# Semaphore clearing split into two barriers per image, with the output store and the K duplication left in flight into the next attention phase

A Trainium2 kernel in raw Bass, reviewed for correctness before it was run.

## The reference

~~~python
import numpy as np
import jax
import jax.numpy as jnp
def _softmax(x, axis=-1):
    return jax.nn.softmax(x, axis=axis)
def _gelu(x):
    return jax.nn.gelu(x, approximate=True)
def _silu(x):
    return jax.nn.silu(x)
def _sigmoid(x):
    return jax.nn.sigmoid(x)
def _layernorm(x, axis=-1, eps=1e-5):
    m = jnp.mean(x, axis=axis, keepdims=True)
    v = jnp.var(x, axis=axis, keepdims=True)
    return (x - m) / jnp.sqrt(v + eps)
def _scatter_add(tgt, idx, src, axis=0):
    return tgt.at[idx].add(src)
def _segment_sum(src, seg, n):
    return jax.ops.segment_sum(src, seg, n)
kernel_name = 'mk_metaformer_d1_conv_nchw512_c7bd1d'
def setup_inputs(seed: int = 0):
    np.random.seed(seed)
    _w = jnp.asarray
    def _rec_inputs():
        import jax
        import jax.numpy as jnp
        _gk = jax.random.key(seed)
        x = -0.0002928 + 1 * jax.random.normal(jax.random.fold_in(_gk, 1), (8, 512, 32, 32), jnp.float32)
        return x
    x = _rec_inputs()
    def _L0_conv_setup():
        import jax, jax.numpy as jnp
        import numpy as np
        C = 512
        NUM_HEADS = 8
        HEAD_DIM = C // NUM_HEADS
        if __name__ == '__main__':
            o = reference(**setup_inputs())
            print(o.shape)
        key = jax.random.key(seed)
        ks = jax.random.split(key, 9)
        s = 1.0 / np.sqrt(C)
        x = jax.random.normal(ks[0], (8, C, 32, 32), dtype=jnp.float32)
        Wq = jax.random.uniform(ks[1], (C, C), jnp.float32, -s, s)
        bq = jax.random.uniform(ks[2], (C,), jnp.float32, -s, s)
        Wk = jax.random.uniform(ks[3], (C, C), jnp.float32, -s, s)
        bk = jax.random.uniform(ks[4], (C,), jnp.float32, -s, s)
        Wv = jax.random.uniform(ks[5], (C, C), jnp.float32, -s, s)
        bv = jax.random.uniform(ks[6], (C,), jnp.float32, -s, s)
        Wo = jax.random.uniform(ks[7], (C, C), jnp.float32, -s, s)
        bo = jax.random.uniform(ks[8], (C,), jnp.float32, -s, s)
        return {'x': x, 'Wq': Wq, 'bq': bq, 'Wk': Wk, 'bk': bk, 'Wv': Wv, 'bv': bv, 'Wo': Wo, 'bo': bo}
    _L0_conv_all = _L0_conv_setup()
    _L0_conv_in = {k: v for k, v in _L0_conv_all.items() if k in ('Wq', 'bq', 'Wk', 'bk', 'Wv', 'bv', 'Wo', 'bo', )}
    del _L0_conv_all
    def _L0_ffn_setup():
        import jax, jax.numpy as jnp
        import numpy as np
        MARK_AX, OP_ADD, OP_SUB = (0, 1, 2)
        ALU_LO, ALU_HI = (16, 32)
        AX_CARRY_LO, AX_CARRY_HI = (48, 64)
        OPCODE_BASE = 80
        OUTPUT_LO, OUTPUT_HI, CARRY = (128, 144, 160)
        NIB_A, NIB_B, OP_START = (0, 1, 10)
        RESULT, CARRY_OUT = (100, 101)
        GE_POS, GE_DIM = (8, 160)
        OPC_ADD, OPC_SUB = (25, 26)
        B, S, D = (8, 4096, 512)
        def _decode_nibble(x, base):
            return jnp.argmax(x[..., base:base + 16] > 0.5, axis=-1).astype(x.dtype)
        def _pipeline(h, W, b):
            for i in range(3):
                h = jnp.einsum('bspd,od->bspo', h, W[i]) + b[i]
                if i < 2:
                    h = jax.nn.relu(h)
            return h
        key = jax.random.key(seed)
        kx, k1, k2, k3, k4 = jax.random.split(key, 5)
        x_bd = jax.random.uniform(kx, (B, S, D), dtype=jnp.float32)
        Wa = jax.random.normal(k1, (3, GE_DIM, GE_DIM), dtype=jnp.float32) * 0.05
        ba = jax.random.normal(k2, (3, GE_DIM), dtype=jnp.float32) * 0.05
        Ws = jax.random.normal(k3, (3, GE_DIM, GE_DIM), dtype=jnp.float32) * 0.05
        bs = jax.random.normal(k4, (3, GE_DIM), dtype=jnp.float32) * 0.05
        return {'x_bd': x_bd, 'Wa': Wa, 'ba': ba, 'Ws': Ws, 'bs': bs}
    _L0_ffn_all = _L0_ffn_setup()
    _L0_ffn_in = {k: v for k, v in _L0_ffn_all.items() if k in ('Wa', 'ba', 'Ws', 'bs', )}
    del _L0_ffn_all
    return {
        "x": x,
        "L0_conv_Wq": _L0_conv_in["Wq"],
        "L0_conv_bq": _L0_conv_in["bq"],
        "L0_conv_Wk": _L0_conv_in["Wk"],
        "L0_conv_bk": _L0_conv_in["bk"],
        "L0_conv_Wv": _L0_conv_in["Wv"],
        "L0_conv_bv": _L0_conv_in["bv"],
        "L0_conv_Wo": _L0_conv_in["Wo"],
        "L0_conv_bo": _L0_conv_in["bo"],
        "L0_ffn_Wa": _L0_ffn_in["Wa"],
        "L0_ffn_ba": _L0_ffn_in["ba"],
        "L0_ffn_Ws": _L0_ffn_in["Ws"],
        "L0_ffn_bs": _L0_ffn_in["bs"],
    }
def reference(x, L0_conv_Wq, L0_conv_bq, L0_conv_Wk, L0_conv_bk, L0_conv_Wv, L0_conv_bv, L0_conv_Wo, L0_conv_bo, L0_ffn_Wa, L0_ffn_ba, L0_ffn_Ws, L0_ffn_bs):
    import jax
    import jax.numpy as jnp
    def _L0_conv_ref(x, Wq, bq, Wk, bk, Wv, bv, Wo, bo):
        import jax, jax.numpy as jnp
        import numpy as np
        C = 512
        NUM_HEADS = 8
        HEAD_DIM = C // NUM_HEADS
        if __name__ == '__main__':
            o = reference(**setup_inputs())
            print(o.shape)
        N, Cc, H, W = x.shape
        S = H * W
        xs = x.reshape(N, Cc, S).transpose(0, 2, 1)
        q = xs @ Wq.T + bq
        k = xs @ Wk.T + bk
        v = xs @ Wv.T + bv
        q = q.reshape(N, S, NUM_HEADS, HEAD_DIM).transpose(0, 2, 1, 3)
        k = k.reshape(N, S, NUM_HEADS, HEAD_DIM).transpose(0, 2, 1, 3)
        v = v.reshape(N, S, NUM_HEADS, HEAD_DIM).transpose(0, 2, 1, 3)
        energy = jnp.einsum('nhqd,nhkd->nhqk', q, k)
        attn = jax.nn.softmax(energy / np.sqrt(HEAD_DIM), axis=3)
        out = jnp.einsum('nhql,nhld->nhqd', attn, v)
        out = out.reshape(N, Cc, S) if False else out.reshape(N, -1, Cc)
        out = out @ Wo.T + bo
        return out.reshape(N, Cc, H, W)
    def _L0_ffn_ref(x_bd, Wa, ba, Ws, bs):
        import jax, jax.numpy as jnp
        import numpy as np
        MARK_AX, OP_ADD, OP_SUB = (0, 1, 2)
        ALU_LO, ALU_HI = (16, 32)
        AX_CARRY_LO, AX_CARRY_HI = (48, 64)
        OPCODE_BASE = 80
        OUTPUT_LO, OUTPUT_HI, CARRY = (128, 144, 160)
        NIB_A, NIB_B, OP_START = (0, 1, 10)
        RESULT, CARRY_OUT = (100, 101)
        GE_POS, GE_DIM = (8, 160)
        OPC_ADD, OPC_SUB = (25, 26)
        B, S, D = (8, 4096, 512)
        def _decode_nibble(x, base):
            return jnp.argmax(x[..., base:base + 16] > 0.5, axis=-1).astype(x.dtype)
        def _pipeline(h, W, b):
            for i in range(3):
                h = jnp.einsum('bspd,od->bspo', h, W[i]) + b[i]
                if i < 2:
                    h = jax.nn.relu(h)
            return h
        x = x_bd
        Bsz, seq, _ = x.shape
        x_ge = jnp.zeros((Bsz, seq, GE_POS, GE_DIM), dtype=x.dtype)
        x_ge = x_ge.at[..., 0, NIB_A].set(_decode_nibble(x, ALU_LO))
        x_ge = x_ge.at[..., 1, NIB_A].set(_decode_nibble(x, ALU_HI))
        x_ge = x_ge.at[..., 0, NIB_B].set(_decode_nibble(x, AX_CARRY_LO))
        x_ge = x_ge.at[..., 1, NIB_B].set(_decode_nibble(x, AX_CARRY_HI))
        x_ge = x_ge.at[..., :, OP_START + OPC_ADD].set(x[..., OPCODE_BASE + OPC_ADD][..., None])
        x_ge = x_ge.at[..., :, OP_START + OPC_SUB].set(x[..., OPCODE_BASE + OPC_SUB][..., None])
        mark = x[..., MARK_AX] > 0.5
        m_add = mark & (x[..., OP_ADD] > 0.5)
        m_sub = mark & ~(x[..., OP_ADD] > 0.5) & (x[..., OP_SUB] > 0.5)
        active = (m_add | m_sub).astype(x.dtype)
        y_add = _pipeline(x_ge, Wa, ba)
        y_sub = _pipeline(x_ge, Ws, bs)
        y = jnp.where(m_add[..., None, None], y_add, jnp.where(m_sub[..., None, None], y_sub, x_ge))
        res_lo = jnp.clip(jnp.round(y[..., 0, RESULT]), 0, 15).astype(jnp.int32)
        res_hi = jnp.clip(jnp.round(y[..., 1, RESULT]), 0, 15).astype(jnp.int32)
        oh_lo = jax.nn.one_hot(res_lo, 16, dtype=x.dtype) * active[..., None]
        oh_hi = jax.nn.one_hot(res_hi, 16, dtype=x.dtype) * active[..., None]
        carry = (jnp.round(y[..., 1, CARRY_OUT]) > 0.5).astype(x.dtype) * active
        out = x
        out = out.at[..., OUTPUT_LO:OUTPUT_LO + 16].add(2.0 * oh_lo)
        out = out.at[..., OUTPUT_HI:OUTPUT_HI + 16].add(2.0 * oh_hi)
        out = out.at[..., CARRY].add(carry)
        return out
    def _gn(v, G=32, eps=1e-5):
        B_, C_, H_, W_ = v.shape
        g = v.reshape(B_, G, C_ // G, H_, W_)
        m = jnp.mean(g, axis=(2, 3, 4), keepdims=True)
        s = jnp.var(g, axis=(2, 3, 4), keepdims=True)
        return ((g - m) / jnp.sqrt(s + eps)).reshape(v.shape)
    def _ln_c(v, eps=1e-6):
        m = jnp.mean(v, axis=1, keepdims=True)
        s = jnp.var(v, axis=1, keepdims=True)
        return (v - m) / jnp.sqrt(s + eps)
    def _ln_t(v, eps=1e-5):
        m = jnp.mean(v, axis=-1, keepdims=True)
        s = jnp.var(v, axis=-1, keepdims=True)
        return (v - m) / jnp.sqrt(s + eps)
    def _to_tokens(v):
        B_, C_, H_, W_ = v.shape
        return v.reshape(B_, C_, H_ * W_).transpose(0, 2, 1)
    def _from_tokens(t, like):
        B_, C_, H_, W_ = like.shape
        return t.transpose(0, 2, 1).reshape(B_, C_, H_, W_)
    x = x + _L0_conv_ref(_ln_c(x), L0_conv_Wq, L0_conv_bq, L0_conv_Wk, L0_conv_bk, L0_conv_Wv, L0_conv_bv, L0_conv_Wo, L0_conv_bo)
    t = _to_tokens(x)
    t = t + _L0_ffn_ref(_ln_t(t), L0_ffn_Wa, L0_ffn_ba, L0_ffn_Ws, L0_ffn_bs)
    x = _from_tokens(t, x)
    return x
_drawn_inputs = setup_inputs
def setup_inputs(seed=0):
    import zlib
    import numpy as np
    out = dict(_drawn_inputs(seed))
    spreads = {}
    factors = {'L0_conv_Wq': 8.0,
     'L0_conv_bq': 8.0,
     'L0_conv_Wk': 8.0,
     'L0_conv_bk': 64.0,
     'L0_conv_Wv': 4.654,
     'L0_conv_bv': 3.855,
     'L0_conv_Wo': 2.982,
     'L0_conv_bo': 12.14}
    for name, (base, spread) in spreads.items():
        noise = np.random.default_rng([zlib.crc32(name.encode()), seed]).standard_normal(out[name].shape)
        drawn = base * np.exp(spread * noise) if base else spread * noise
        out[name] = jnp.asarray(drawn.astype(out[name].dtype))
    for name, factor in factors.items():
        out[name] = (out[name] * factor).astype(out[name].dtype)
    return out
~~~

## The kernel before

This version passed the check below.

Parts that the change does not touch are left out, as marked.

~~~python
from contextlib import ExitStack
import concourse.bass as bass
from concourse import mybir
ALU = mybir.AluOpType
ACT = mybir.ActivationFunctionType
AX = mybir.AxisListType
F32 = mybir.dt.float32
F32R = mybir.dt.float32r
P = 128
N_IMG, C, HW = 8, 512, 1024
HEADS = 8
D = C // HEADS
CT = C // P
ST = HW // P
NCH = HW // 512
STEPS = HEADS * ST
GE = 160
TAIL = GE - P
SEL = 112
NF = 32
ROUND = 12582912.0
QSCALE = 1.0 / 8.0
def f32(ap):
    return ap.bitcast(F32)
def build(nc, x, wqk, bqk, wv, wo, bv, bo_rep, w0, w0mask, w1, w2, ident_d, ramp_d, iota_d, out):
    ctx = ExitStack()
    with ctx:
        def sb(name, shape, dt=F32, c=ctx):
            return c.enter_context(nc.sbuf_tensor(name, shape, dt))
        def ps(name, shape, c, dt=F32):
            return c.enter_context(nc.psum_tensor(name, shape, dt))
        def sem(name):
            return ctx.enter_context(nc.semaphore(name))
        wqk_s = nc.dram_tensor("wqk_split", (HEADS, P, 2, CT * P), F32, kind="Internal").ap()
        wv_s = nc.dram_tensor("wv_split", (P, 2, CT * C), F32, kind="Internal").ap()
        wo_s = nc.dram_tensor("wo_split", (P, 2, CT * C), F32, kind="Internal").ap()
# ... lines 37 to 46 left out
        OT = sb("OT", [P, CT, HW])
# ... lines 48 to 97 left out
                @block.vector
                def _(dve):
                    dve.wait_ge(s_prep_in, 16 * len(loads))
                    dve.tensor_scalar(raw_q, raw_q, QSCALE, None, ALU.mult).then_inc(s_prep_v, 1)
                    dve.tensor_scalar(b_qk[0:D, :], b_qk[0:D, :], QSCALE, None, ALU.mult).then_inc(s_prep_v, 1)
                    dve.wait_ge(s_prep_v, 1)
                    dve.wait_ge(s_prep_hi, 1)
                    dve.tensor_tensor(lo[:, :], raw[:, :], f32(hi[:, :]), ALU.subtract).then_inc(s_prep_lo, 1)
                    dve.wait_ge(s_prep_hi, 3)
                    dve.tensor_tensor(lov[:, 0:CT * C], rawv[:, :], f32(hiv[:, 0:CT * C]), ALU.subtract)\
                       .then_inc(s_prep_lo, 1)
                    dve.tensor_tensor(lov[:, CT * C:], rawo[:, :], f32(hiv[:, CT * C:]), ALU.subtract)\
                       .then_inc(s_prep_lo, 1)
                    dve.wait_ge(s_prep_hi, 6)
                    dve.tensor_tensor(W1L[:, :, :].rearrange("p a b -> p (a b)"), w1r[:, :],
                                      f32(W1H[:, :, :].rearrange("p a b -> p (a b)")), ALU.subtract)
                    dve.tensor_tensor(W2S[:, :, 4:8], w2r[:, :, :], f32(W2S[:, :, 0:4]), ALU.subtract)
                    dve.tensor_tensor(w0l[:, :], w0r[:, :], f32(w0h[:, :]), ALU.subtract).then_inc(s_prep_v, 1)
                    dve.wait_ge(s_prep_v, 3)
                    dve.tensor_scalar(w0l[:, :], w0l[:, :], w0m[:, 1:2], None, ALU.mult).then_inc(s_prep_v, 1)
                    dve.wait_ge(s_prep_v, 4)
                    dve.scalar_tensor_tensor(out=W0[:, :, :].rearrange("p a b -> p (a b)"), in0=f32(w0h[:, :]),
                                             scalar=w0m[:, 0:1], in1=w0l[:, :], op0=ALU.mult, op1=ALU.add)
        names = """f_x f_wv f_wqk0 f_wqk1 f_tok f_copy f_stat f_var f_std f_norm f_back f_hi f_lo f_v f_vhi f_vlo
                   f_qk f_qk_hi f_qk_lo f_kdup
                   a_w0 a_w1 a_scores a_max a_exp a_recip a_norm a_tr a_hi a_lo a_pv a_obot a_o a_proj a_proj_out a_proj_hi
                   a_proj_lo a_qk
                   b_x0 b_x1 b_x2 b_x3 b_wo b_bias b_ohi b_olo b_y b_res b_tok b_copy b_stat b_var b_std b_sel b_scale b_vec b_feat
                   b_ft b_ftc b_l0 b_h1hi b_h1lo b_l1 b_h2hi b_h2lo b_l2 b_add b_back b_out b_store""".split()
        S = {n: sem(n) for n in names}
        nums = sorted(s.num for s in S.values())
        assert nums == list(range(nums[0], nums[0] + len(nums)))
        spent = range(nums[0], nums[-1] + 1)
        at_XH = nc.sbuf_base
        XH = sb("XH", [P, CT, HW], F32R)
        WO = nc.alloc_sbuf_tensor_at("WO", [P, 2, CT, C], F32R, offset=at_XH)
        at_XL = nc.sbuf_base
        XL = sb("XL", [P, CT, HW], F32R)
        X = nc.alloc_sbuf_tensor_at("X", [P, CT, HW], F32, offset=at_XL)
        assert at_XH % 32 == 0 and at_XL - at_XH == CT * HW * 4
        T = {
            "XH": XH, "XL": XL, "WO": WO, "X": X,
            "VS": sb("VS", [P, ST, HEADS, 2 * D], F32R),
            "QS": [sb(f"QS{i}", [P, HW], F32R) for i in range(2)],
            "KHL": [sb(f"KHL{i}", [P, 2, HW], F32R) for i in range(2)],
            "WQ": [sb(f"WQ{i}", [P, 2, CT, P], F32R) for i in range(2)],
            "OT": OT, "ident": ident, "b_qk": b_qk, "b_v": b_v, "bo_all": bo_all, "ramp": ramp, "iota": iota,
            "W0": W0, "W1H": W1H, "W1L": W1L, "W2S": W2S,
        }
        T["WV"] = [z[:, :, :].rearrange("p a (b n) -> p (a b) n", n=C) for z in T["KHL"]]
        dram = {
            "x": x.rearrange("n (t p) s -> n p t s", p=P),
            "out": out.rearrange("n (t p) s -> n p t s", p=P),
            "wqk": wqk_s, "wv": wv_s, "wo": wo_s,
        }
        between(nc, "first", S, dram, T, None, 0)
        nc.all_engine_barrier(sems_to_clear=spent)
        with nc.Fori(0, N_IMG - 1) as img:
            attention(nc, "loop", S, dram, T, img + 1)
            between(nc, "loop", S, dram, T, img, img + 1)
            nc.all_engine_barrier(sems_to_clear=spent)
        attention(nc, "last", S, dram, T, None)
        between(nc, "last", S, dram, T, N_IMG - 1, None)
def between(nc, tag, S, dram, T, done, nxt):
    with ExitStack() as c:
        X1 = None
        if done is not None:
            X1 = c.enter_context(nc.sbuf_tensor(f"X1_{tag}", [P, CT, HW], F32))
        norms(nc, tag, S, dram, T, X1, done, nxt)
        network(nc, tag, S, dram, T, X1, done, nxt)
def qk_project(pe, bank, W, XH, XL, chunk, part=(0, 12)):
    passes = [(w, xx, k) for w, xx in ((0, XH), (1, XH), (0, XL)) for k in range(CT)]
    for n in range(*part):
        w, xx, k = passes[n]
        mm = pe.matmul(bank, W[:, w, k, :], xx[:, k, chunk * 512:(chunk + 1) * 512],
                       start=(n == 0), stop=(n == len(passes) - 1))
    return mm
def rstd_of(dve, s_done, s_std, std, r, tmp, nb, mean, eps_var, base):
    n = base
    def step(ins):
        nonlocal n
        ins.then_inc(s_done, 1)
        n += 1
        dve.wait_ge(s_done, n)
    dve.wait_ge(s_std, 1)
    step(dve.reciprocal(r, std))
# ... lines 184 to 189 left out
def norms(nc, tag, S, dram, T, X1, done, nxt):
    back, front = done is not None, nxt is not None
    with ExitStack() as c:
        def sb(name, shape, dt=F32):
            return c.enter_context(nc.sbuf_tensor(f"{name}_{tag}", shape, dt))
        def bank(name):
            return c.enter_context(nc.psum_tensor(f"{name}_{tag}", [P, 512], F32))
        OT, XH, XL, WO, X, ident = (T[k] for k in ("OT", "XH", "XL", "WO", "X", "ident"))
        if back:
            OH = sb("OH", [P, CT, HW], F32R)
            OL = sb("OL", [P, CT, HW], F32R)
        if front:
            stats = sb("f_stats", [P, ST, 6])
            mv = sb("f_mv", [P, ST, 2])
# ... lines 204 to 211 left out
        order = ["H0", "T0", "T1", "O0", "H1", "T2", "T3", "O1", "T4", "T5", "O2", "H2", "T6", "T7", "O3", "LN",
                 "O4", "H3", "O5", "O6", "O7", "B0", "B1", "B2", "B3", "B4", "B5", "B6", "B7"]
        order = [o for o in order if (back if o[0] in "HO" else front)]
        def tile(s):
            return X[:, :, s * P:(s + 1) * P]
        @block.sync
        def _(sp):
            if back:
                for t in range(CT):
                    sp.dma_start(X1[:, t, :], dram["x"][done, :, t, :]).then_inc(S[f"b_x{t}"], 16)
            elif front:
                for t in range(CT):
                    sp.dma_start(X[:, t, :], dram["x"][nxt, :, t, :]).then_inc(S["f_x"], 16)
            if front:
                for k in range(2):
                    sp.dma_start(f32(T["WV"][k].rearrange("p k n -> p (k n)")), dram["wv"][:, k, :])\
                      .then_inc(S["f_wv"], 16)
                for h in range(2):
                    sp.dma_start(f32(T["WQ"][h][:, :, :, :].rearrange("p a k n -> p a (k n)")), dram["wqk"][h])\
                      .then_inc(S[f"f_wqk{h}"], 16)
        @block.tensor
        def _(pe):
            for o in order:
                n = int(o[1]) if o[1].isdigit() else 0
                if o[0] == "O":
                    t, half = divmod(n, NCH)
                    if n == 0:
                        pe.wait_ge(S["b_wo"], 32)
                    if half == 0:
                        pe.wait_ge(S["b_olo"], t + 1)
                    if n >= 2:
                        pe.wait_ge(S["b_res"], n - 1)
                    passes = [(z, w, k) for z, w in ((OH, 0), (OL, 0), (OH, 1)) for k in range(CT)]
                    for m, (z, w, k) in enumerate(passes):
                        rows = z[:, k, t * 2 * P:(t + 1) * 2 * P].rearrange("p (c two) -> p c two", two=2)[:, :, half]
                        mm = pe.matmul(po[n % 2][:, :], rows, WO[:, w, k, :], start=(m == 0), stop=(m == 11))
                    mm.then_inc(S["b_y"], 1)
                elif o[0] == "T":
                    if n == 0:
                        pe.wait_ge(S["f_x"], 16 * CT)
                    if n >= 3:
                        pe.wait_ge(S["f_copy"], n - 2)
                    for t in range(CT):
                        mm = pe.transpose(pt[n % 3][:, t * P:(t + 1) * P], X[:, t, n * P:(n + 1) * P], ident[:, :])
                    mm.then_inc(S["f_tok"], 1)
                elif o[0] == "B":
                    pe.wait_ge(S["f_norm"], n + 1)
                    if n >= 3:
                        pe.wait_ge(S["f_lo"], n - 2)
                    for t in range(CT):
                        mm = pe.transpose(pt[n % 3][:, t * P:(t + 1) * P], X[:, t, n * P:(n + 1) * P], ident[:, :])
                    mm.then_inc(S["f_back"], 1)
        @block.scalar
        def _(act):
            for o in order:
                n = int(o[1]) if o[1].isdigit() else 0
                bank_tile = pt[n % 3][:, :].rearrange("p (t n) -> p t n", t=CT)
                if o[0] == "H":
                    rows = slice(n * 2 * P, (n + 1) * 2 * P)
                    act.activation(OH[:, :, rows], OT[:, :, rows], ACT.Copy).then_inc(S["b_ohi"], 1)
                elif o[0] == "T":
                    act.wait_ge(S["f_tok"], n + 1)
                    act.activation(tile(n), bank_tile, ACT.Copy).then_inc(S["f_copy"], 1)
                elif o == "LN":
                    act.wait_ge(S["f_var"], 1)
                    act.activation(std[:, :], ev[:, :], ACT.Sqrt).then_inc(S["f_std"], 1)
                elif o[0] == "B":
                    act.wait_ge(S["f_back"], n + 1)
                    act.activation(XH[:, :, n * P:(n + 1) * P], bank_tile, ACT.Copy).then_inc(S["f_hi"], 1)
        @block.vector
        def _(dve):
            for o in order:
                n = int(o[1]) if o[1].isdigit() else 0
                if o[0] == "H":
                    rows = slice(n * 2 * P, (n + 1) * 2 * P)
                    dve.wait_ge(S["b_ohi"], n + 1)
                    dve.tensor_tensor(OL[:, :, rows], OT[:, :, rows], f32(OH[:, :, rows]), ALU.subtract)\
                       .then_inc(S["b_olo"], 1)
                elif o[0] == "O":
                    t, half = divmod(n, NCH)
                    xs = X1[:, t, half * 512:(half + 1) * 512]
                    dve.wait_ge(S["b_y"], n + 1)
                    dve.wait_ge(S["b_bias"], n + 1)
                    dve.tensor_tensor(xs, po[n % 2][:, :], xs, ALU.add).then_inc(S["b_res"], 1)
                elif o[0] == "T":
                    dve.wait_ge(S["f_copy"], n + 1)
                    dve.bn_stats(stats[:, n, :], tile(n)).then_inc(S["f_stat"], 1)
                elif o == "LN":
                    dve.wait_ge(S["f_stat"], ST)
                    for s in range(ST):
                        dve.bn_aggr(mv[:, s, :], stats[:, s, :]).then_inc(S["f_stat"], 1)
                    dve.wait_ge(S["f_stat"], 2 * ST)
                    dve.tensor_scalar(ev[:, :], mv[:, :, 1], 1e-6, None, ALU.add).then_inc(S["f_var"], 1)
                    rstd_of(dve, S["f_var"], S["f_std"], std[:, :], r[:, :], tmp[:, :], nb[:, :],
                            mv[:, :, 0], ev[:, :], 1)
                elif o[0] == "B":
                    dve.wait_ge(S["f_hi"], n + 1)
                    cs = slice(n * P, (n + 1) * P)
                    dve.tensor_tensor(XL[:, :, cs], pt[n % 3][:, :].rearrange("p (t n) -> p t n", t=CT),
                                      f32(XH[:, :, cs]), ALU.subtract).then_inc(S["f_lo"], 1)
        @block.gpsimd
        def _(pool):
            if back:
                for t in range(CT):
                    pool.wait_ge(S[f"b_x{t}"], 16)
                    for half in range(NCH):
                        xs = X1[:, t, half * 512:(half + 1) * 512]
                        pool.tensor_tensor(xs, xs, T["bo_all"][:, :], ALU.add).then_inc(S["b_bias"], 1)
            if front:
                pool.wait_ge(S["f_var"], 7)
                for s in range(ST):
                    pool.tensor_scalar(tile(s), tile(s), r[:, s:s + 1], nb[:, s:s + 1], ALU.mult, ALU.add)\
                        .then_inc(S["f_norm"], 1)
def network(nc, tag, S, dram, T, X1, done, nxt):
    back, front = done is not None, nxt is not None
    with ExitStack() as c:
        def sb(name, shape, dt=F32):
            return c.enter_context(nc.sbuf_tensor(f"{name}_{tag}", shape, dt))
        def bank(name):
            return c.enter_context(nc.psum_tensor(f"{name}_{tag}", [P, 512], F32))
        XH, XL, VS, QS, WQ = (T[k] for k in ("XH", "XL", "VS", "QS", "WQ"))
        KH, KL = ([z[:, i, :] for z in T["KHL"]] for i in range(2))
        ident, b_qk, W0, W1H, W1L, W2S = (T[k] for k in ("ident", "b_qk", "W0", "W1H", "W1L", "W2S"))
        WV = T["WV"]
        if back:
            XN = sb("XN", [P, ST, SEL])
# ... lines 338 to 352 left out
            XNR = sb("XNR", [P, ST, 2], F32R)
            XNL = sb("XNL", [P, ST, 2])
            G = sb("G", [P, ST, 2, 5])
            F = sb("F", [P, ST, 2, NF])
            FT = sb("FT", [NF, 2 * HW], F32R)
# ... lines 358 to 363 left out
            YS = sb("YS", [P, ST, 2, 2])
            YR = sb("YR", [P, ST, 2])
            EQ = sb("EQ", [P, ST, 2, 16])
            CY = sb("CY", [P, ST])
            ph = [bank(f"b_ph{i}") for i in range(3)]
            py = bank("b_py")
        pa = [bank(f"b_pa{i}") for i in range(2)]
        pv = [bank(f"f_pv{i}") for i in range(2)]
        NQ = 4
        block = c.enter_context(nc.Block())
        order = ["T0", "T1", "T2", "T3", "V0", "T4", "T5", "T6", "T7", "S0", "V1", "S1", "V2", "S2", "V3", "S3",
                 "V4", "V5", "F0", "F1", "F2", "F3", "L00", "L01", "L10", "V6", "L20", "L02", "L11", "V7", "L21",
                 "L03", "L12", "Q0", "L22", "Q1", "L13", "L23", "S4", "Q2", "Q3",
                 "R0", "R1", "R2", "R3", "R4", "R5", "R6", "R7"]
        order = [o for o in order if (front if o[0] in "VQ" else back)]
        def tile(s):
            return X1[:, :, s * P:(s + 1) * P]
        projected = [o for o in order if o[0] in "VQ"]
        @block.sync
        def _(sp):
            if front:
                for h in range(2):
                    sp.wait_ge(S["f_qk_lo"], NCH * (h + 1))
                    sp.dma_start(f32(KH[h][0:D, :]), f32(KH[h][D:P, :])).then_inc(S["f_kdup"], 16)
                    sp.dma_start(f32(KL[h][0:D, :]), f32(KL[h][D:P, :])).then_inc(S["f_kdup"], 16)
            if back:
                for n in range(NCH):
                    sp.wait_ge(S["b_out"], 4 * (n + 1))
                    cs = slice(n * 512, (n + 1) * 512)
                    sp.dma_start(dram["out"][done, :, :, cs], X1[:, :, cs]).then_inc(S["b_store"], 16)
                sp.wait_ge(S["b_store"], 16 * NCH)
            if front:
                sp.wait_ge(S["f_kdup"], 64)
        @block.gpsimd
        def _(pool):
            if back:
                pool.wait_ge(S["b_sel"], 1)
                for s in range(ST):
                    pool.tensor_scalar(tile(s), tile(s), r1[:, s:s + 1], nb[:, s:s + 1], ALU.mult, ALU.add)\
                        .then_inc(S["b_scale"], 1)
        @block.tensor
        def _(pe):
            for o in order:
                n = int(o[1:])
                if o[0] in "VQ":
                    i = projected.index(o)
                    if i >= 2:
                        if projected[i - 2][0] == "V":
                            pe.wait_ge(S["f_vlo"], i - 1)
                        else:
                            pe.wait_ge(S["f_qk_lo"], i - 1 - ST)
                    if o[0] == "V":
                        if n == 0:
                            pe.wait_ge(S["f_wv"], 32)
                        passes = [(z, w, k) for z, w in ((XH, 0), (XL, 0), (XH, 1)) for k in range(CT)]
                        for m, (z, w, k) in enumerate(passes):
                            mm = pe.matmul(pv[i % 2][:, :], z[:, k, n * P:(n + 1) * P], WV[w][:, k, :],
                                           start=(m == 0), stop=(m == len(passes) - 1))
                        mm.then_inc(S["f_v"], 1)
                    else:
                        h, chunk = divmod(n, NCH)
                        pe.wait_ge(S[f"f_wqk{h}"], 16)
                        qk_project(pe, pv[i % 2][:, :], WQ[h], XH, XL, chunk).then_inc(S["f_qk"], 1)
                elif o[0] == "T":
                    if n >= 2:
                        pe.wait_ge(S["b_copy"], n - 1)
                    for t in range(CT):
                        mm = pe.transpose(pa[n % 2][:, t * P:(t + 1) * P], X1[:, t, n * P:(n + 1) * P], ident[:, :])
                    mm.then_inc(S["b_tok"], 1)
                elif o[0] == "F":
                    if n == 0:
                        pe.wait_ge(S["b_feat"], 1)
                        pe.wait_ge(S["b_copy"], ST)
                    if n >= 2:
                        pe.wait_ge(S["b_ftc"], n - 1)
# ... lines 439 to 450 left out
                elif o[0:2] == "L1":
# ... lines 452 to 454 left out
                    for m in range(2):
# ... lines 456 to 458 left out
                        for k in range(3):
                            if m == 0:
                                pe.wait_ge(S["b_h1lo"], 3 * q + k + 1)
                            K = P if k < 2 else 2 * TAIL + 2
# ... lines 463 to 467 left out
                elif o[0:2] == "L2":
                    q = int(o[2])
                    pe.wait_ge(S["b_h2lo"], 2 * (q + 1))
                    for k in range(4):
                        j = 4 * q + k
                        ts = slice(k * P, (k + 1) * P)
                        for m in range(2):
                            K = P if m == 0 else TAIL + 2
# ... lines 476 to 489 left out
        def _(act):
            for o in order:
                n = int(o[1:])
                i = projected.index(o) if o in projected else 0
                if o[0] == "V":
                    act.wait_ge(S["f_v"], n + 1)
                    act.activation(VS[:, n, :, 0:D], pv[i % 2][:, :].rearrange("p (h d) -> p h d", h=HEADS),
                                   ACT.Copy).then_inc(S["f_vhi"], 1)
                elif o[0] == "Q":
                    h, chunk = divmod(n, NCH)
                    cs = slice(chunk * 512, (chunk + 1) * 512)
                    act.wait_ge(S["f_qk"], n + 1)
                    act.activation(QS[h][0:D, cs], pv[i % 2][0:D, :], ACT.Identity, bias=b_qk[0:D, h:h + 1])
                    act.activation(KH[h][D:P, cs], pv[i % 2][D:P, :], ACT.Identity, bias=b_qk[D:P, h:h + 1])\
                       .then_inc(S["f_qk_hi"], 1)
                elif o[0] == "T":
                    act.wait_ge(S["b_tok"], n + 1)
                    act.activation(tile(n), pa[n % 2][:, :].rearrange("p (t n) -> p t n", t=CT), ACT.Copy)\
                       .then_inc(S["b_copy"], 1)
                elif o == "S0":
                    act.wait_ge(S["b_var"], 1)
                    act.activation(std[:, :], ev[:, :], ACT.Sqrt).then_inc(S["b_std"], 1)
                elif o[0] == "F":
                    act.wait_ge(S["b_ft"], n + 1)
                    act.activation(FT[:, n * 512:(n + 1) * 512], pa[n % 2][0:NF, :], ACT.Copy)\
                       .then_inc(S["b_ftc"], 1)
                elif o[0:2] == "L0":
                    q = int(o[2])
                    for m in range(3):
                        act.wait_ge(S["b_l0"], 3 * q + m + 1)
                        if q >= 2 and m == 0:
                            act.wait_ge(S["b_l1"], 2 * (q - 1))
                        act.activation(H1H[q % 2][:, m, :], ph[m][:, :], ACT.Relu).then_inc(S["b_h1hi"], 1)
                elif o[0:2] == "L1":
                    q = int(o[2])
                    for m in range(2):
                        act.wait_ge(S["b_l1"], 2 * q + m + 1)
                        if q >= 1 and m == 0:
                            act.wait_ge(S["b_l2"], q)
                        act.activation(H2H[:, m, :], pa[m][:, :], ACT.Relu).then_inc(S["b_h2hi"], 1)
                elif o[0] == "R":
                    act.wait_ge(S["b_back"], n + 1)
                    act.activation(tile(n), pa[n % 2][:, :].rearrange("p (t n) -> p t n", t=CT), ACT.Copy)\
                       .then_inc(S["b_out"], 1)
        @block.vector
        def _(dve):
            count = [0]
            def step(ins):
                ins.then_inc(S["b_vec"], 1)
                count[0] += 1
                dve.wait_ge(S["b_vec"], count[0])
            def rstd():
                dve.wait_ge(S["b_stat"], ST)
                for s in range(ST):
                    dve.bn_aggr(mv[:, s, :], stats[:, s, :]).then_inc(S["b_stat"], 1)
                dve.wait_ge(S["b_stat"], 2 * ST)
                dve.tensor_scalar(ev[:, :], mv[:, :, 1], 1e-5, None, ALU.add).then_inc(S["b_var"], 1)
                dve.memset(F[:, :, :, :], 0.0)
                dve.memset(G[:, :, :, :], 1.0)
                rstd_of(dve, S["b_var"], S["b_std"], std[:, :], r[:, :], tmp[:, :], nb[:, :],
                        mv[:, :, 0], ev[:, :], 1)
                step(dve.tensor_scalar(r1[:, :], r[:, :], 1.0, None, ALU.add))
            def select():
                for s in range(ST):
                    last = dve.tensor_scalar(XN[:, s, :], X1[:, 0, s * P:s * P + SEL], r[:, s:s + 1], nb[:, s:s + 1],
                                             ALU.mult, ALU.add)
                last.then_inc(S["b_sel"], 1)
                dve.wait_ge(S["b_sel"], 1)
            def nibbles():
                group = above[:, :, :].rearrange("p s (g k) -> p (s g) k", k=16)
# ... lines 560 to 567 left out
            def features():
# ... lines 569 to 580 left out
                for net in range(2):
                    mk = mask[:, :, net:net + 1]
                    for nib in range(2):
# ... lines 584 to 586 left out
                        for base in (20 + 2 * net, 24 + 2 * net):
                            last = dve.tensor_tensor(F[:, :, nib, base:base + 2], XNL[:, :, :],
                                                     mk.to_broadcast([P, ST, 2]), ALU.mult)
                last.then_inc(S["b_feat"], 1)
            def results():
                dve.wait_ge(S["b_l2"], NQ)
# ... lines 593 to 615 left out
                step(last)
                dve.wait_ge(S["b_scale"], ST)
                wide = X1[:, 1, :].rearrange("p (s n) -> p s n", n=P)
                dve.scalar_tensor_tensor(out=wide[:, :, 0:32], in0=EQ[:, :, :, :].rearrange("p s n k -> p s (n k)"),
                                         scalar=2.0, in1=wide[:, :, 0:32], op0=ALU.mult, op1=ALU.add)
                dve.tensor_tensor(wide[:, :, 32], wide[:, :, 32], CY[:, :], ALU.add).then_inc(S["b_add"], 1)
            for o in order:
                n = int(o[1:])
                i = projected.index(o) if o in projected else 0
                if o[0] == "V":
                    dve.wait_ge(S["f_vhi"], n + 1)
                    dve.tensor_tensor(VS[:, n, :, D:2 * D], pv[i % 2][:, :].rearrange("p (h d) -> p h d", h=HEADS),
                                      f32(VS[:, n, :, 0:D]), ALU.subtract).then_inc(S["f_vlo"], 1)
                elif o[0] == "Q":
                    h, chunk = divmod(n, NCH)
                    dve.wait_ge(S["f_qk_hi"], n + 1)
                    split_qk(dve, pv[i % 2], QS[h], KH[h], KL[h], b_qk[:, h:h + 1], chunk)\
                        .then_inc(S["f_qk_lo"], 1)
                elif o[0] == "T":
                    dve.wait_ge(S["b_copy"], n + 1)
                    dve.bn_stats(stats[:, n, :], tile(n)).then_inc(S["b_stat"], 1)
                elif o == "S0":
                    rstd()
# ... lines 639 to 666 left out
def attention(nc, tag, S, dram, T, nxt):
    with ExitStack() as c:
        def sb(name, shape, dt=F32):
            return c.enter_context(nc.sbuf_tensor(f"{name}_{tag}", shape, dt))
        XH, XL, VS, QS, WQ = (T[k] for k in ("XH", "XL", "VS", "QS", "WQ"))
        KH, KL = ([z[:, i, :] for z in T["KHL"]] for i in range(2))
        ident, b_qk, b_v, OT = (T[k] for k in ("ident", "b_qk", "b_v", "OT"))
        PR = [sb(f"PR{i}", [P, HW]) for i in range(2)]
        PH = [sb(f"PH{i}", [P, ST, 512], F32R) for i in range(2)]
        PL = [sb(f"PL{i}", [P, ST, 512], F32R) for i in range(2)]
        OB = [sb(f"OB{i}", [D, 512]) for i in range(2)]
        QK = sb("QK", [P, 512])
        HL = sb("HL", [P, 2, 512], F32R)
# ... lines 680 to 682 left out
        pS = [c.enter_context(nc.psum_tensor(f"pS{i}_{tag}", [P, HW], F32)) for i in range(2)]
        pT = [c.enter_context(nc.psum_tensor(f"pT{i}_{tag}", [P, 512], F32)) for i in range(2)]
        pJ = c.enter_context(nc.psum_tensor(f"pJ_{tag}", [P, 512], F32))
        pO = c.enter_context(nc.psum_tensor(f"pO_{tag}", [P, 512], F32))
# ... lines 687 to 690 left out
        def splitting(g):
            head, r = (g + 2) // ST + 1, (g + 2) % ST
            return (head, r // 4) if r % 4 == 0 and 2 <= head < HEADS else None
        @block.sync
        def _(sp):
# ... lines 696 to 700 left out
            for h in range(2, HEADS):
                sp.wait_ge(S["a_scores"], ST * (h - 1))
                for n in range(NCH):
                    cs = slice(n * 512, (n + 1) * 512)
                    sp.wait_ge(S["a_proj_lo"], NCH * (h - 2) + n + 1)
                    for half in range(2):
                        ps = slice(half * D, (half + 1) * D)
                        sp.dma_start(f32(QS[h % 2][ps, cs]), f32(HL[0:D, half, :])).then_inc(S["a_qk"], 16)
                        sp.dma_start(f32(T["KHL"][h % 2][ps, :, cs]), f32(HL[D:P, :, :])).then_inc(S["a_qk"], 16)
                if h + 2 < HEADS:
                    weights(h + 2)
            sp.wait_ge(S["a_proj"], NCH * (HEADS - 2))
            for k in range(2):
                sp.dma_start(f32(T["WO"][:, k, :, :].rearrange("p k n -> p (k n)")), dram["wo"][:, k, :])\
                  .then_inc(S["b_wo"], 16)
            if nxt is not None:
                for t in range(CT):
                    sp.dma_start(T["X"][:, t, :], dram["x"][nxt, :, t, :]).then_inc(S["f_x"], 16)
            sp.wait_ge(S["a_qk"], 64 * NCH * (HEADS - 2))
        @block.tensor
        def _(pe):
            def scores(g):
                h, t = divmod(g, ST)
                if t == 0 and h >= 2:
                    pe.wait_ge(S["a_qk"], 64 * NCH * (h - 1))
                if g >= 2:
                    pe.wait_ge(S["a_exp"], g - 1)
                q = QS[h % 2][:, t * P:(t + 1) * P]
                for n in range(NCH):
                    cs = slice(n * 512, (n + 1) * 512)
                    pe.matmul(pS[g % 2][:, cs], q, KH[h % 2][:, cs], start=True, stop=False)
                    mm = pe.matmul(pS[g % 2][:, cs], q, KL[h % 2][:, cs], start=False, stop=True)
                mm.then_inc(S["a_scores"], 1)
            def turn(g):
                pe.wait_ge(S["a_norm"], g + 1)
                for half in range(2):
                    if g >= 1:
                        pe.wait_ge(S["a_lo"], 2 * (g - 1) + half + 1)
                    for k in range(4):
                        kb = 4 * half + k
                        mm = pe.transpose(pT[half][:, k * P:(k + 1) * P], PR[g % 2][:, kb * P:(kb + 1) * P],
                                          ident[:, :])
                    mm.then_inc(S["a_tr"], 1)
            def project(h, chunk, *part):
                if part[0] == 0:
                    pe.wait_ge(S[f"a_w{h % 2}"], 16 * (h // 2))
                    if 2 * (h - 2) + chunk > 0:
# ... lines 748 to 759 left out
                    pe.matmul(pO[:, :], v, PH[ck % 2][:, kb, :], start=(kb == 0), stop=False)
                    mm = pe.matmul(pO[:, :], v, PL[ck % 2][:, kb, :], start=False, stop=(kb == ST - 1))
                if part[1] == ST:
                    mm.then_inc(S["a_pv"], 1)
            scores(0)
            scores(1)
            for g in range(STEPS + 4):
                if g + 2 < STEPS:
                    scores(g + 2)
                if g >= 4 and g % 4 > 0:
                    values(g // 4 - 1, ((0, 3), (3, 6), (6, 8))[g % 4 - 1])
                if g < STEPS:
                    turn(g)
                if projection(g):
                    project(*projection(g))
        @block.scalar
        def _(act):
            def exp(g):
                act.wait_ge(S["a_max"], g + 1)
                if g >= 2:
                    act.wait_ge(S["a_tr"], 2 * (g - 1))
                act.activation(PR[g % 2][:, :], pS[g % 2][:, :], ACT.Exp, bias=nmax[:, g:g + 1],
                               accum_out=rsum[:, g:g + 1]).then_inc(S["a_exp"], 1)
            exp(0)
            for g in range(STEPS + 5):
                if g + 1 < STEPS:
                    exp(g + 1)
                if g >= 8 and g % 4 == 0:
                    ck = g // 4 - 2
                    act.wait_ge(S["a_pv"], ck + 1)
                    if ck >= 2:
                        act.wait_ge(S["a_o"], ck - 1)
                    act.activation(OB[ck % 2][:, :], pO[D:P, :], ACT.Identity,
                                   bias=b_v[D:P, ck // 2:ck // 2 + 1]).then_inc(S["a_obot"], 1)
                if splitting(g):
                    h, n = splitting(g)
                    i = NCH * (h - 2) + n
                    act.wait_ge(S["a_proj"], i + 1)
                    if i > 0:
                        act.wait_ge(S["a_proj_lo"], i)
                    act.activation(QK[:, :], pJ[:, :], ACT.Identity, bias=b_qk[:, h:h + 1])\
                       .then_inc(S["a_proj_out"], 1)
                if g < STEPS:
                    ck = g // 4
                    if ck >= 2:
                        act.wait_ge(S["a_pv"], ck - 1)
                    for half in range(2):
# ... lines 807 to 810 left out
                if splitting(g):
                    h, n = splitting(g)
                    i = NCH * (h - 2) + n
                    act.wait_ge(S["a_proj_out"], i + 1)
                    if i > 0:
# ... lines 816 to 818 left out
        def _(dve):
# ... lines 820 to 829 left out
            for g in range(STEPS + 5):
                if g + 2 < STEPS:
                    rowmax(g + 2)
                if g + 1 < STEPS:
                    recip(g + 1)
                if g >= 8 and g % 4 == 0:
                    ck = g // 4 - 2
                    hh, n = divmod(ck, 2)
# ... lines 838 to 840 left out
                    for jp in range(2):
                        last = dve.tensor_tensor(OT[jp * D:(jp + 1) * D, :, cols], by_query[0][:, jp], by_query[1][:, jp],
                                                 ALU.add)
                    last.then_inc(S["a_o"], 1)
# ... lines 845 to 853 left out
        def _(pool):
            for g in range(STEPS):
                pool.wait_ge(S["a_recip"], g + 1)
                pool.tensor_scalar(PR[g % 2][:, :], PR[g % 2][:, :], rinv[:, g:g + 1], 1.0, ALU.mult, ALU.mult)\
                    .then_inc(S["a_norm"], 1)
                if g >= 1 and splitting(g - 1):
                    h, n = splitting(g - 1)
                    i = NCH * (h - 2) + n
                    pool.wait_ge(S["a_proj_hi"], i + 1)
                    pool.tensor_tensor(HL[:, 1, :], QK[:, :], f32(HL[:, 0, :]), ALU.subtract)\
                        .then_inc(S["a_proj_lo"], 1)
def kernel(x, L0_conv_Wq, L0_conv_bq, L0_conv_Wk, L0_conv_bk, L0_conv_Wv, L0_conv_bv, L0_conv_Wo, L0_conv_bo,
# ... lines 866 to 903 left out
    arrays = {
# ... lines 905 to 916 left out
        "ramp": np.tile(np.arange(16, 0, -1, dtype=f)[None, :], (P, 1)),
        "iota": np.tile(np.arange(16, dtype=f)[None, :], (P, 1)),
# ... lines 919 to 921 left out
    aps = [nc.dram_tensor(k, v.shape, mybir.dt.from_np(v.dtype), kind="ExternalInput").ap()
           for k, v in arrays.items()]
    out = nc.dram_tensor("out_0", (N_IMG, C, HW), F32, kind="ExternalOutput").ap()
# ... lines 925 to 928 left out
~~~

## The change

The change stops the sync engine from waiting, at the end of each image's network phase but the last, for the output store and for the copy of K onto the lower partitions. Those DMAs now run under the next attention phase, where the first user of each result waits: TensorE before the first scores of heads 0 and 1, ScalarE before its first exponential. To allow this, the semaphores are cleared in two groups at two points, so that each group is cleared when none of its DMAs is outstanding. The two K copies per head become one DMA, and a small memset before the first image stands in for a store that does not exist yet.

~~~diff
--- before.py
+++ after.py
@@ -117,18 +117,20 @@
                     dve.tensor_scalar(w0l[:, :], w0l[:, :], w0m[:, 1:2], None, ALU.mult).then_inc(s_prep_v, 1)
                     dve.wait_ge(s_prep_v, 4)
                     dve.scalar_tensor_tensor(out=W0[:, :, :].rearrange("p a b -> p (a b)"), in0=f32(w0h[:, :]),
                                              scalar=w0m[:, 0:1], in1=w0l[:, :], op0=ALU.mult, op1=ALU.add)
-        names = """f_x f_wv f_wqk0 f_wqk1 f_tok f_copy f_stat f_var f_std f_norm f_back f_hi f_lo f_v f_vhi f_vlo
-                   f_qk f_qk_hi f_qk_lo f_kdup
+        names = """f_x b_wo f_wv f_wqk0 f_wqk1 f_tok f_copy f_stat f_var f_std f_norm f_back f_hi f_lo f_v f_vhi f_vlo
+                   f_qk f_qk_hi f_qk_lo f_kdup0 f_kdup1
                    a_w0 a_w1 a_scores a_max a_exp a_recip a_norm a_tr a_hi a_lo a_pv a_obot a_o a_proj a_proj_out a_proj_hi
                    a_proj_lo a_qk
-                   b_x0 b_x1 b_x2 b_x3 b_wo b_bias b_ohi b_olo b_y b_res b_tok b_copy b_stat b_var b_std b_sel b_scale b_vec b_feat
+                   b_x0 b_x1 b_x2 b_x3 b_bias b_ohi b_olo b_y b_res b_tok b_copy b_stat b_var b_std b_sel b_scale b_vec b_feat
                    b_ft b_ftc b_l0 b_h1hi b_h1lo b_l1 b_h2hi b_h2lo b_l2 b_add b_back b_out b_store""".split()
         S = {n: sem(n) for n in names}
         nums = sorted(s.num for s in S.values())
         assert nums == list(range(nums[0], nums[0] + len(nums)))
-        spent = range(nums[0], nums[-1] + 1)
+        loaded = range(nums[0], nums[0] + 2)
+        spent = range(nums[0] + 2, nums[-1] + 1)
+        assert {S["f_x"].num, S["b_wo"].num} == set(loaded)
         at_XH = nc.sbuf_base
         XH = sb("XH", [P, CT, HW], F32R)
         WO = nc.alloc_sbuf_tensor_at("WO", [P, 2, CT, C], F32R, offset=at_XH)
         at_XL = nc.sbuf_base
@@ -150,14 +152,16 @@
             "out": out.rearrange("n (t p) s -> n p t s", p=P),
             "wqk": wqk_s, "wv": wv_s, "wo": wo_s,
         }
         between(nc, "first", S, dram, T, None, 0)
-        nc.all_engine_barrier(sems_to_clear=spent)
+        nc.all_engine_barrier(sems_to_clear=loaded)
         with nc.Fori(0, N_IMG - 1) as img:
             attention(nc, "loop", S, dram, T, img + 1)
+            nc.all_engine_barrier(sems_to_clear=spent)
             between(nc, "loop", S, dram, T, img, img + 1)
-            nc.all_engine_barrier(sems_to_clear=spent)
+            nc.all_engine_barrier(sems_to_clear=loaded)
         attention(nc, "last", S, dram, T, None)
+        nc.all_engine_barrier(sems_to_clear=spent)
         between(nc, "last", S, dram, T, N_IMG - 1, None)
 def between(nc, tag, S, dram, T, done, nxt):
     with ExitStack() as c:
         X1 = None
@@ -383,18 +387,17 @@
         def _(sp):
             if front:
                 for h in range(2):
                     sp.wait_ge(S["f_qk_lo"], NCH * (h + 1))
-                    sp.dma_start(f32(KH[h][0:D, :]), f32(KH[h][D:P, :])).then_inc(S["f_kdup"], 16)
-                    sp.dma_start(f32(KL[h][0:D, :]), f32(KL[h][D:P, :])).then_inc(S["f_kdup"], 16)
+                    sp.dma_start(f32(T["KHL"][h][0:D, :, :]), f32(T["KHL"][h][D:P, :, :]))\
+                      .then_inc(S[f"f_kdup{h}"], 16)
             if back:
                 for n in range(NCH):
                     sp.wait_ge(S["b_out"], 4 * (n + 1))
                     cs = slice(n * 512, (n + 1) * 512)
                     sp.dma_start(dram["out"][done, :, :, cs], X1[:, :, cs]).then_inc(S["b_store"], 16)
-                sp.wait_ge(S["b_store"], 16 * NCH)
-            if front:
-                sp.wait_ge(S["f_kdup"], 64)
+                if not front:
+                    sp.wait_ge(S["b_store"], 16 * NCH)
         @block.gpsimd
         def _(pool):
             if back:
                 pool.wait_ge(S["b_sel"], 1)
@@ -532,8 +535,10 @@
                     act.activation(tile(n), pa[n % 2][:, :].rearrange("p (t n) -> p t n", t=CT), ACT.Copy)\
                        .then_inc(S["b_out"], 1)
         @block.vector
         def _(dve):
+            if not back:
+                dve.memset(T["OT"][:, 0, 0:1], 0.0).then_inc(S["b_store"], 16 * NCH)
             count = [0]
             def step(ins):
                 ins.then_inc(S["b_vec"], 1)
                 count[0] += 1
@@ -720,8 +725,10 @@
         @block.tensor
         def _(pe):
             def scores(g):
                 h, t = divmod(g, ST)
+                if t == 0 and h < 2:
+                    pe.wait_ge(S[f"f_kdup{h}"], 16)
                 if t == 0 and h >= 2:
                     pe.wait_ge(S["a_qk"], 64 * NCH * (h - 1))
                 if g >= 2:
                     pe.wait_ge(S["a_exp"], g - 1)
@@ -779,8 +786,9 @@
                 if g >= 2:
                     act.wait_ge(S["a_tr"], 2 * (g - 1))
                 act.activation(PR[g % 2][:, :], pS[g % 2][:, :], ACT.Exp, bias=nmax[:, g:g + 1],
                                accum_out=rsum[:, g:g + 1]).then_inc(S["a_exp"], 1)
+            act.wait_ge(S["b_store"], 16 * NCH)
             exp(0)
             for g in range(STEPS + 5):
                 if g + 1 < STEPS:
                     exp(g + 1)
~~~

## The check

The check is the build for the chip, then a run in the instruction-level simulator with its race detector on. The run must end, and the outputs must be finite and agree with the reference within bounds. The ways it can end:

A. it passes
B. a data race: two accesses to the same memory (SBUF, PSUM or DRAM) that nothing orders, a PSUM bank conflict among them
C. a semaphore race: a wait that different increments can meet, or an increment or clear that is not ordered with a wait and can change what the wait sees
D. deadlock or hang: instructions wait on each other for ever, whether the build finds the cycle, the simulator stops, or the run times out
E. NaN or inf turns up in an output or on the way
F. wrong values: finite, but they differ from the reference by more than the check allows
G. a read of memory that was never written or still holds another tile's data, or an access out of bounds
H. the build refuses the kernel: no space, an operand or instruction that the hardware rules do not allow, or a check of the builder such as low-precision accumulation
I. the chip stops the program with an error

## The review, before the run

**X1 while its store is in flight (highest risk).** `between` allocates X1 first, 4·1024·4 = 16 KiB per partition. `attention` allocates from the same base: PR0 and PR1 (8 KiB), then PH0 (16 KiB). X1 therefore lies under PR0, PR1 and the first half of PH0.
- ScalarE makes the first PR write, in `exp(0)`, now behind `act.wait_ge(S["b_store"], 16 * NCH)`.
- GpSimd writes PR only after `a_recip`, which follows `a_exp`. PH is filled from turned PR, later still.
- PL, OB, QK and HL start at 40 KiB or beyond, and the small statistics tiles appear to follow them. VectorE's early row maxima therefore miss X1.
- The next `dma_start(X1...)` in `norms` comes after a barrier that ScalarE reaches past its wait.

**K duplication.** One DMA per head copies `T["KHL"][h][D:P, :, :]` onto `[0:D]`, the same bytes as the two old copies.
- Its sources are complete, through `sp.wait_ge(S["f_qk_lo"], NCH * (h + 1))`.
- The only reader is `scores`, which waits `f_kdup{h}` ≥ 16 at `t == 0`. Each head has its own semaphore, so head 1's partial completions cannot meet head 0's wait.
- The next writer is SP's head-2 or head-3 DMA, after `a_scores` ≥ 8 or 16. TensorE has passed the matching wait by then.
- WV aliases KHL, and its reload in `norms` is after attention.

**`loaded` = {f_x, b_wo}.** Both rise in attention (64 and 32) and TensorE waits for the full counts in `norms`. They are cleared after `between`. In "first", f_x is 64 and waited, and b_wo is 0. Leaving them out of the mid-image clear is required, because the X and WO loads may cross it.

**`spent`, cleared after attention.** Every DMA increment in it has a full wait.
- b_x0..3: GpSimd. f_wv, f_wqk, a_w and f_kdup: TensorE.
- a_qk: SP, 64·2·6. b_store: ScalarE, 32.
- b_store reaches 32 by the memset before trip 0, and by two stores of 16 on each later trip. The clear after the last attention removes the old 32, so the final `sp.wait_ge(S["b_store"], 16 * NCH)` cannot pass early.
- The stale f_ and b_ values that now survive into attention are not tested by its visible code, apart from f_kdup and b_store.

**Compute increments at the new clear.** The last `a_o` increment has no wait: ScalarE waits only up to 14 of 16, and TensorE up to 15. The previous kernel already let ScalarE read OT in `norms` with no `a_o` wait and passed. The block exit must therefore order completed VectorE work before other engines, and that also covers the increment against the clear.

**Trips.** Through "first", the seven loop trips and "last", the `b_store` increments made in each are followed by their wait and then the clear, except that the last image's stores have a wait and no clear. No wait depends on a later instruction of its own engine, so no cycle appears.

**memset.** `T["OT"][:, 0, 0:1]` is fp32 `[128, 1]`, and OT has no reader in "first". Attention overwrites OT before `norms` reads it. No NaN source is added and no arithmetic changes.

**Least trust: build conventions.** `assert {S["f_x"].num, S["b_wo"].num} == set(loaded)` needs the allocator to number upward, while the old code only proved contiguity. `then_inc(S["b_store"], 16 * NCH)` on a VectorE instruction adds 32, where the Trainium skill's overview describes compute increments of 1. That semaphore also serves DMA later, though only after a clear, so it is 0 at first DMA use as the skill's DMA page asks. Neither looks forbidden. The omitted attention lines could also name an f_ or b_ semaphore, which is unlikely given the a_ prefix.

Chances: A 0.82, B 0.04, C 0.05, D 0.01, E 0.005, F 0.01, G 0.01, H 0.05, I 0.005.

Forecast: A

## The result

The version passed the check.

## Which parts matter

Each of these was run through the same check:

- the change without its part at lines 536 to 536 (from `count = [0]`) of the kernel before: deadlocked ("DeadlockException: Deadlock detected! / simulate(): machine quiescent with 61 timeline(s) still parked — deadlock: /   core 0 I-2213: parked on SemWait { wait: SyncWait { sync_type: semaphore, id: 175, ant_name: Some("b_store"), wait_mode: sem_ge_imm, wait_value: Some(32), wait_reg: None }, receive_overhead_ns: 4 }")

## Why

**The opening credit of b_store.** One run decides this. The new wait is in `attention`, on ScalarE: `act.wait_ge(S["b_store"], 16 * NCH)`, which is 32.

- In code order on trip 0, this wait comes first. Next comes `nc.all_engine_barrier(sems_to_clear=spent)`, and only then the two stores in `network`.
- Before trip 0, apart from the weight preparation, only `between(nc, "first", ...)` has run, and it stores no output. Its memset supplies the 32 through `.then_inc(S["b_store"], 16 * NCH)`.
- The change without that part deadlocked on a `b_store` wait with `wait_value: Some(32)`. The message names no engine. By the code, ScalarE waits for SP's stores, and SP cannot pass the barrier that ScalarE has not reached.

The passing run also shows that the build and the simulator accept a VectorE increment of 32.

**b_store on later trips.** The two stores give 2 × 16 = 32. The next attention waits for all 32, the clear of `spent` follows, and then the next stores begin. After the last attention the clear removes the 32 of trip 6. The final `sp.wait_ge(S["b_store"], 16 * NCH)` therefore counts only the last image's stores. Without that clear it would pass on the old value (not run).

**X1 while its store reads it.** `between` and `attention` both allocate from what the stack has freed, so the PR tiles come to lie where X1 was. The first PR write is `exp(0)`, directly after the wait. GpSimd's PR write follows `a_recip`, which needs a finished exponential. Without the wait, ScalarE could overwrite X1 while the store reads it (not run).

**Two clear groups.** SP issues the WO and X loads inside `attention`, and nothing there waits for them. `f_x` and `b_wo` can still be rising at the mid-image barrier, so `spent` leaves them out. TensorE takes the full counts in `norms`, `pe.wait_ge(S["f_x"], 16 * CT)` and `pe.wait_ge(S["b_wo"], 32)`, before the `loaded` clear at the end of the trip. In the other direction, the DMAs that raise `b_store`, `f_kdup0` and `f_kdup1` may be in flight at that later barrier, and `loaded` leaves them out. Clearing everything at either barrier would set a clear against DMA increments in flight (not run).

**K duplication.** The copy starts after `sp.wait_ge(S["f_qk_lo"], NCH * (h + 1))`. `scores` takes `pe.wait_ge(S[f"f_kdup{h}"], 16)` at the first step of heads 0 and 1. With one DMA per semaphore, 16 means that this DMA has landed. On one shared semaphore, head 1's partial increments could help meet head 0's wait (not run); the Trainium skill's "DMA: Bandwidth & Descriptors" describes that failure.

The next overwrite of these buffers, for heads 2 and 3, waits `a_scores` ≥ 8 and ≥ 16. Both come after TensorE has passed the matching wait.

**Not settled.** Only the memset part was taken out and run. That each of the other waits and the split of the clears is needed rests on reading the code. The exact tile addresses and the attention lines left out are not shown, and no run measures whether the change saves time.

## On a chip

The pass does not show a chip accepting a VectorE increment of 32. The Trainium skill's "Trainium Kernel Development and Optimization" states that compute semaphores increment by 1, and nothing shown settles this case. The moved DMA waits ask for full totals of 16 or 32, which that skill's DMA page gives as the condition for landed data, but how the overlapped DMAs are timed on a chip is not shown.

## The review in hindsight

The forecast was right. The deciding step was following `b_store` over every trip: "b_store reaches 32 by the memset before trip 0, and by two stores of 16 on each later trip." The run without the memset confirms that this credit is needed. The review also found that X1 lies under the PR tiles and that ScalarE's wait stands before the first write there. It explained why `f_x` and `b_wo` have to stay out of the mid-image clear.

One argument is stated too briefly. "No wait depends on a later instruction of its own engine, so no cycle appears" rules out a cycle if dependence is followed through other engines and barriers, a step the review does not write out. In the run without the memset, the increments left to meet ScalarE's wait are those of SP's stores. The cycle closes through `nc.all_engine_barrier(sems_to_clear=spent)`, which ScalarE must reach before SP can go on to the stores. The count of `b_store`, made a few lines earlier, is what closes this risk for that semaphore.

The place given least trust, the numbering assert and the increment of 32, did no harm.

## What to carry to other kernels

When a wait moves from the end of one loop trip into the next, count the semaphore for the first trip, where no earlier work has raised it. Here the version without the opening increment deadlocked. Treat every all-engine barrier between a wait and its raiser as an edge of the wait graph. For DMAs left in flight, give each wait a count that only full completion can reach, since the Trainium skill's DMA page says that partial increments from two DMAs on one semaphore can meet a wait early.
